# A change to a kernel

A Trainium2 kernel in raw Bass. Each change is traced through the code before it is run; then its result is given, and at the end why.

## The inputs

From the reference program:

~~~python
kernel_name = 'mk_vit_tower_cls_d2_tok_img768_r4_ea8677'
~~~

The reference program's inputs, by name, type and shape:

~~~text
x: float32 [32, 3, 96, 96]
cls_tok: float32 [1, 1, 192]
L0_tok_W: float32 [768, 192]
L0_tok_b: float32 [192]
L0_tok_positions: float32 [1, 192, 14, 14]
L0_tok_cls_embedding: float32 [1, 1, 192]
L0_attn_A_w1: float32 [192, 384]
L0_attn_A_b1: float32 [384]
L0_attn_A_w2: float32 [384, 16]
L0_attn_A_b2: float32 [16]
L0_attn_B_w1: float32 [192, 384]
L0_attn_B_b1: float32 [384]
L0_attn_B_w2: float32 [384, 16]
L0_attn_B_b2: float32 [16]
L0_attn_C_w1: float32 [192, 384]
L0_attn_C_b1: float32 [384]
L0_attn_C_w2: float32 [384, 16]
L0_attn_C_b2: float32 [16]
L0_attn_d_w1: float32 [192, 192]
L0_attn_d_b1: float32 [192]
L0_attn_d_w2: float32 [192, 192]
L0_attn_d_b2: float32 [192]
L0_attn_D_param: float32 [192]
L0_attn_log_dt: float32 [192]
L0_ffn_Wr: float32 [8, 192]
L0_ffn_Wi: float32 [8, 768, 192]
L0_ffn_bi: float32 [8, 768]
L0_ffn_Wo: float32 [8, 192, 768]
L0_ffn_bo: float32 [8, 192]
L1_attn_down_W: float32 [192, 96]
L1_attn_down_b: float32 [96]
L1_attn_up_W: float32 [96, 192]
L1_attn_up_b: float32 [192]
L1_attn_f_in_W: float32 [96, 384]
L1_attn_f_conv_w: float32 [192, 4]
L1_attn_f_conv_b: float32 [192]
L1_attn_f_xproj_W: float32 [192, 56]
L1_attn_f_dt_W: float32 [24, 192]
L1_attn_f_dt_b: float32 [192]
L1_attn_f_A_log: float32 [192, 16]
L1_attn_f_D: float32 [192]
L1_attn_f_out_W: float32 [192, 96]
L1_attn_f_ln_g: float32 [96]
L1_attn_f_ln_b: float32 [96]
L1_attn_b_in_W: float32 [96, 384]
L1_attn_b_conv_w: float32 [192, 4]
L1_attn_b_conv_b: float32 [192]
L1_attn_b_xproj_W: float32 [192, 56]
L1_attn_b_dt_W: float32 [24, 192]
L1_attn_b_dt_b: float32 [192]
L1_attn_b_A_log: float32 [192, 16]
L1_attn_b_D: float32 [192]
L1_attn_b_out_W: float32 [192, 96]
L1_attn_b_ln_g: float32 [96]
L1_attn_b_ln_b: float32 [96]
L1_ffn_router_w: float32 [8, 192]
L1_ffn_router_b: float32 [8]
L1_ffn_expert_w: float32 [8, 192, 192]
L1_ffn_expert_b: float32 [8, 192]
~~~

## The kernel

This version passes the check below. Parts that the changes do not touch are left out, as marked.

~~~python
import numpy as np
import concourse.bass as bass
from concourse import mybir
from contextlib import ExitStack
BATCH, SEQ, D = 32, 38, 192
GROUPS = 4
IMG = BATCH // GROUPS
T = IMG * SEQ
HALF = T // 2
GRID = 6
NP = GRID * GRID
KP, PDIM = 6, 128
DM, DR = 128, 64
PK = T + HALF
NSEQ = PK // SEQ
NS = 16
NC = 2
STEPS = NS // NC
# ... lines 19 to 26 stand in the diff
TILES, TW = 3, 102
# ... lines 28 to 38 left out
def _layout(widths):
    at, out = 0, {}
# ... lines 41 to 44 left out
PAD = DM + DR + 2 * DR
W128A = [
    ("tok_W", KP * D), ("posm", NP), ("posr", NP), ("tok_b", 2), ("cls_m", 2), ("cls_r", 2),
    ("log_dt", 2), ("sign", 1), ("fAlog", FEAT_BLOCKS), ("bAlog", FEAT_BLOCKS),
    ("m1_w", 1344), ("m1_b", 11), ("m2_w0", 6 * NBLK), ("m2_w1", 3 * NBLK), ("m2_b", 2),
# ... lines 50 to 56 stand in the diff
for _d in "fb":
    W128 += [(_d + "in_x", PAD), (_d + "in_z", PAD), (_d + "cw", 8), (_d + "cb", 2), (_d + "xdt", RANK), (_d + "xb", NBLK), (_d + "xc", NBLK),
             (_d + "xdt_r", RANK), (_d + "xb_r", NBLK), (_d + "xc_r", NBLK), (_d + "dtw", PAD), (_d + "dtb", 2),
# ... lines 60 to 70 left out
    def __init__(self, sem, per_group, start=0):
        self.sem, self.per_group, self.start = sem, per_group, start
    def after(self, g, k):
        return g * self.per_group + (self.start + k)
def later(signal):
    return Signal(signal.sem, signal.per_group, GROUPS * signal.per_group)
class Stage:
    pass
def vit_tower(nc, x_p, c128a, c64a, c128, c64, sel_d, ex_m, ex_r, ex_b, out_m, out_r):
    fp32, bf16, i32, u32 = mybir.dt.float32, mybir.dt.bfloat16, mybir.dt.int32, mybir.dt.uint32
    ALU, ACT, AX = mybir.AluOpType, mybir.ActivationFunctionType, mybir.AxisListType
    with ExitStack() as ctx:
        def sb(name, shape, dt=fp32):
            return ctx.enter_context(nc.sbuf_tensor(name, shape, dt))
        def sem(name):
            return ctx.enter_context(nc.semaphore(name))
        def sig(name, per_group):
            return Signal(sem(name), per_group)
        CM = sb("CM", [128, C128])
        CR = sb("CR", [128, C64])
        SELF = sb("SELF", [128, 2 * NS])
        SEL = sb("SEL", [128, 2 * NS], bf16)
# ... lines 93 to 99 stand in the diff
        neg_dt0 = sb("neg_dt0", [128, 2])
        negA = sb("negA", [128, 2 * FEAT_BLOCKS])
# ... lines 102 to 108 left out
        def cm(name, a=0, b=None, p=128, p0=0):
            buf, (at, width) = (CMA, ATA[name]) if name in ATA else (CM, AT[name])
            return buf[p0:p, at + a:at + (width if b is None else b)]
# ... lines 112 to 118 left out
        P, M, Q = Stage(), Stage(), Stage()
        L = Stage()
        FW, BW = Stage(), Stage()
# ... lines 122 to 160 left out
        HID = sb("HID", [128, 10, T])
# ... lines 162 to 164 left out
        ZS = sb("ZS", [128, PK])
# ... lines 166 to 174 stand in the diff
        KEEP = sb("KEEP", [TW, TILES, 2 * EXPERTS + 4])
# ... lines 176 to 179 left out
        block_f = sb("block_f", [TW, 5, BLOCKS])
# ... lines 181 to 189 stand in the diff
        YSUM1, PAIR1 = Q.TM[:, :], Q.OM[:, :]
# ... lines 191 to 208 left out
        DIRS = (FW, BW)
        L.Cm, L.Cr, L.VE, L.RS, L.SQm, L.SQr, L.Xm, L.Xr = P.Cm, P.Cr, P.VE, P.RS, P.SQm, P.SQr, M.Xm, M.Xr
        L.Hm, L.Hr, L.HrK, L.XrK, L.SQrK = P.Hm, P.Hr, P.HrK, M.XrK, P.SQrK
# ... lines 212 to 223 stand in the diff
        s_const = [sem(f"s_const{i}") for i in range(3)]
# ... lines 225 to 231 left out
        out_rows = [sem(f"out_rows{i}") for i in range(3)]
# ... lines 233 to 239 stand in the diff
            s.ln_centred, s.ln_squares = sig(n + "_ln_centred", 2 * count), sig(n + "_ln_squares", 2 * count)
            s.ln_log, s.ln_rstd, s.ln_x = sig(n + "_ln_log", count), sig(n + "_ln_rstd", count), sig(n + "_ln_x", count)
# ... lines 242 to 249 stand in the diff
            s.scanned, s.prod_ready, s.summed = (sig(n + x, count * STEPS) for x in ("_scanned", "_prod_ready", "_summed"))
            s.w_ready = sig(n + "_w_ready", count)
        norm_signals(P, "p", 1)
        norm_signals(M, "m", 1)
        for s, was in ((L, M), (Q, P)):
            s.ln_mean, s.ln_var, s.ln_centred, s.ln_squares = (later(x) for x in (was.ln_mean, was.ln_var, was.ln_centred, was.ln_squares))
# ... lines 256 to 267 stand in the diff
        P.work = P
# ... lines 269 to 317 left out
        def second_pass(eng, part_a, part_b):
# ... lines 319 to 321 left out
            with eng.Fori(1, GROUPS - 1) as g:
                part_a(g, g - 1)
                part_b(g, g - 1, g + 1)
            part_a(GROUPS - 1, GROUPS - 2)
# ... lines 326 to 331 stand in the diff
            return (i, p - 1) if p else (i - 1, 2)
# ... lines 333 to 336 left out
        def is_first(g):
            return isinstance(g, int) and g == 0
# ... lines 339 to 341 left out
        def _(sp):
            sp.dma_start(xp[:, :, :], x_p[0, :, :, :]).then_inc(s_x, 16)
            sp.dma_start(CMA, c128a[:, :]).then_inc(s_const[0], 16)
            sp.dma_start(CRA[0:DR, :], c64a[:, :]).then_inc(s_const[0], 16)
            for i in range(3):
                a, b = SEG128[i], SEG128[i + 1]
                sp.dma_start(CM[:, a:b], c128[:, a:b]).then_inc(s_const[i], 16)
                a, b = SEG64[i], SEG64[i + 1]
                sp.dma_start(CR[0:DR, a:b], c64[:, a:b]).then_inc(s_const[i], 16)
            sp.wait_ge(prep_pool, 2)
            zeros = slots_d.rearrange("(p j r) n -> p j (r n)", p=128, j=8)
            for j in range(8):
                sp.dma_start(zeros[:, j, :], ZERO).then_inc(s_zero, 16)
            def first(s, p, m):
                if m is not None:
                    sp.wait_ge(scan_out.sem, scan_out.after(m, 1))
                    sp.dma_start(h_md[bass.ds(m, 1), :, :].rearrange("g p t -> p (g t)"), M.Hm[:, :]).then_inc(h_stored.sem, 16)
                    sp.dma_start(h_rd[bass.ds(m, 1), :, :].rearrange("g p t -> p (g t)"), M.Hr[:, :]).then_inc(h_stored.sem, 16)
# ... lines 360 to 372 left out
            def load_block(i, p):
# ... lines 374 to 376 left out
                if not early(b, 3):
                    sp.wait_ge(t_mm.sem, t_mm.after(b - 3, 1))
                sp.dma_start(XB[:, p, :], slots_d.rearrange("(a r) n -> a r n", r=128)[bass.ds(place, 1), :, :].rearrange("a r n -> r (a n)")).then_inc(s_block[p], 16)
                if not early(b, 3):
                    sp.wait_ge(narrow_mm.sem, narrow_mm.after(b - 3, 1))
                sp.dma_start(WX[:, p, :], ex_m[bass.ds(expert, 1), :, :].rearrange("e p n -> p (e n)")).then_inc(s_weights[p], 16)
                sp.dma_start(WXR[DR:128, p, :], ex_r[bass.ds(expert, 1), :, :].rearrange("e p n -> p (e n)")).then_inc(s_weights[p], 16)
                sp.dma_start(WXB[0:1, p, :], ex_b[bass.ds(expert, 1), :, :].rearrange("e p n -> p (e n)")).then_inc(s_weights[p], 16)
            over_blocks(sp, load_block)
            def load_keep(g):
                sp.dma_start(KEEP[:, :, :].rearrange("p t n -> p (t n)"), keep_d[bass.ds(g, 1), :, :].rearrange("g p n -> p (g n)")).then_inc(keep_loaded.sem, 16)
            def load_h(g):
                sp.dma_start(M.Hm[:, :], h_md[bass.ds(g, 1), :, :].rearrange("g p t -> p (g t)")).then_inc(h_loaded.sem, 16)
                sp.dma_start(M.Hr[:, :], h_rd[bass.ds(g, 1), :, :].rearrange("g p t -> p (g t)")).then_inc(h_loaded.sem, 16)
            load_keep(0)
            sp.wait_ge(h_stored.sem, h_stored.after(GROUPS, 0))
            load_h(0)
            def load_next(g):
                sp.wait_ge(mixed.sem, mixed.after(g, TILES))
                load_keep(g + 1)
                sp.wait_ge(M.residual.sem, M.residual.after(g, 1))
                load_h(g + 1)
            def store(g):
# ... lines 400 to 411 stand in the diff
            nc.gpsimd.memset(ones_d[:, :], 1.0 / D)
# ... lines 413 to 418 left out
            def sum_step(g, c):
                pool.wait_ge(P.prod_ready.sem, P.prod_ready.after(g, c + 1))
                if c == 0:
                    nc.gpsimd.tensor_tensor(YSUM1, PR[:, c % 2, 0, :], PR[:, c % 2, 1, :], ALU.add).then_inc(P.summed.sem, 1)
                    pool.wait_ge(P.summed.sem, P.summed.after(g, c + 1))
                    pool.sem_inc(y1_added.sem, 1)
                else:
                    pool.wait_ge(y1_added.sem, y1_added.after(g, c))
                    nc.gpsimd.tensor_tensor(PAIR1, PR[:, c % 2, 0, :], PR[:, c % 2, 1, :], ALU.add).then_inc(P.summed.sem, 1)
                    pool.wait_ge(P.summed.sem, P.summed.after(g, c + 1))
                    nc.gpsimd.tensor_tensor(YSUM1, YSUM1, PAIR1, ALU.add).then_inc(y1_added.sem, 1)
# ... lines 430 to 436 left out
            def first(s, p, m):
                if s is not None:
                    pool.wait_ge(P.w_ready.sem, P.w_ready.after(s, 1))
# ... lines 440 to 455 left out
                if m is not None:
                    pool.dma_start(keep_d[bass.ds(m, 1), :, :].rearrange("g p n -> p (g n)"),
                                   KEEP[:, :, :].rearrange("p t n -> p (t n)")).then_inc(scattered.sem, 16)
# ... lines 459 to 466 stand in the diff
                pool.dma_start(outs_d.rearrange("(b r) n -> b r n", r=128)[bass.ds(b, 1), :, :].rearrange("b r n -> r (b n)"), YB[:, p, :]).then_inc(out_rows[p], 16)
# ... lines 468 to 477 left out
            def product_step(g, k, c):
# ... lines 479 to 485 stand in the diff
                                        ALU.mult).then_inc(q_product.sem, 1)
            def part_a(g, tail):
                if g is not None:
                    for c in range(QSTEPS):
# ... lines 490 to 503 left out
        def _(act):
# ... lines 505 to 507 left out
            nc.scalar.activation(dt0[:, :], cm("log_dt"), ACT.Exp).then_inc(prep_act, 1)
# ... lines 509 to 535 left out
            def copy_set(s, g, i, buf, bank, bias):
# ... lines 537 to 539 left out
                nc.scalar.activation(s.S3[:, buf, :], PS[:, bank, 0:T], ACT.Identity, **kw).then_inc(s.set_copied.sem, 1)
# ... lines 541 to 544 left out
            def ratio(s, g):
                act.wait_ge(s.gap_ready.sem, s.gap_ready.after(g, 1))
                nc.scalar.activation(s.gs[0:TW, 3, :], s.gs[0:TW, 2, :], ACT.Exp).then_inc(s.ratio_ready.sem, 1)
            def hidden(g, first, last):
                for j in range(first, last):
                    act.wait_ge(hid_mm.sem, hid_mm.after(g, j + 1))
                    dst, rows = (HID[:, j, :], 128) if j < 10 else (HIDr, DR)
                    nc.scalar.activation(dst, PS[0:rows, HIDDEN_BANKS[j], 0:T], ACT.Silu,
                                         bias=cm("m1_b", j, j + 1, p=rows)).then_inc(hid_ready.sem, 1)
            def in_copies(g, k):
                act.wait_ge(in_mm.sem, in_mm.after(g, k + 1))
                nc.scalar.activation(XS, PS[:, X_BANK, 0:PK], ACT.Copy).then_inc(in_copied.sem, 1)
                nc.scalar.activation(DIRS[k].ZS, PS[:, Z_BANK[k], 0:PK], ACT.Silu)
            def inputs(g, k):
# ... lines 559 to 561 left out
                nc.scalar.activation(s.URr[:, 0:HALF], s.CV[0:DR, T:PK], ACT.Silu)
                nc.scalar.activation(s.URr[:, HALF:T], s.CV[DR:128, T:PK], ACT.Silu).then_inc(u_ready.sem, 1)
# ... lines 564 to 575 stand in the diff
                last.then_inc(dt_raw.sem, 1)
            def softplus(g, k):
                s = DIRS[k]
                act.wait_ge(abs_dt.sem, abs_dt.after(g, k + 1))
                nc.scalar.activation(s.OM[:, :], s.TM[:, :], ACT.Exp, scale=-1.0).then_inc(exp_dt.sem, 1)
# ... lines 581 to 594 stand in the diff
                    act.wait_ge(b_times_a.sem, b_times_a.after(g, c - 1))
                    act.wait_ge(ap_ready.sem, ap_ready.after(g, c - 1))
                for h, cols in enumerate(MAIN_REST):
                    last = nc.scalar.activation(dA[:, c % 2, :, cols], PS[:, A_BANK:A_BANK + NC, cols], ACT.Exp,
                                                scale=neg_dt0[:, h:h + 1])
                last.then_inc(P.da_ready.sem, 1)
            def output(g, k):
                act.wait_ge(out_mm.sem, out_mm.after(g, k + 1))
                nc.scalar.activation(DIRS[k].YT, PS[0:BN, AFTER_BANK[k], 0:T], ACT.Copy).then_inc(out_copied.sem, 1)
# ... lines 604 to 746 left out
        def _(dve):
# ... lines 748 to 770 left out
            def scale(s, g, li):
# ... lines 772 to 789 left out
            def gates_top(s, g, bank):
                (L, q, oh1, oh2, L2, w), (m1, m2, gap, ratio, den, inv, w2, rk) = gate_views(s)
                rank = cm("rank", p=TW).unsqueeze(1).broadcast_to([TW, TILES, EXPERTS])
                dve.wait_ge(s.logits_T.sem, s.logits_T.after(g, 1))
                link(s, g, nc.vector.tensor_copy(L, PS[0:TW, bank, 0:TILES * EXPERTS].rearrange("p (t e) -> p t e", e=EXPERTS)))
                def pick(src, m, oh):
                    link(s, g, nc.vector.tensor_reduce(m, src, AX.X, ALU.max))
                    link(s, g, nc.vector.tensor_tensor(q, src, over(m), ALU.is_equal))
                    link(s, g, nc.vector.tensor_tensor(q, q, rank, ALU.mult))
                    link(s, g, nc.vector.tensor_reduce(rk, q, AX.X, ALU.max))
                    link(s, g, nc.vector.tensor_tensor(oh, q, over(rk), ALU.is_equal))
# ... lines 801 to 839 left out
            def gates_rows(s, g, bank):
                dve.wait_ge(s.gates_T.sem, s.gates_T.after(g, 1))
                nc.vector.tensor_copy(s.LW, PS[0:EXPERTS, bank, 0:T]).then_inc(s.gates_T_ready.sem, 1)
            def start_sum(s, g, bank01, bank2):
                dve.wait_ge(s.bias_mm.sem, s.bias_mm.after(g, 1))
                nc.vector.tensor_copy(s.ACC[0:TW, 0:2, :], PS[0:TW, bank01, 0:2 * D].rearrange("p (t n) -> p t n", n=D))
                nc.vector.tensor_copy(s.ACC[0:TW, 2, :], PS[0:TW, bank2, 0:D]).then_inc(s.acc_started.sem, 1)
                dve.wait_ge(s.acc_started.sem, s.acc_started.after(g, 1))
            def flat(ap, back):
                ap = ap.rearrange("p n t -> p (n t)")
                return ap[:, ::-1] if back else ap
            def scan_step(g, c):
                dve.wait_ge(P.b_bc.sem, P.b_bc.after(g, c + 1))
                nc.vector.tensor_tensor(BB[:, c % 2], P.WV[:, :].unsqueeze(1).broadcast_to([128, NC, PK]),
                                        PS[:, B_BANK:B_BANK + NC, 0:PK], ALU.mult).then_inc(P.b_read.sem, 1)
                dve.wait_ge(P.b_read.sem, P.b_read.after(g, c + 1))
                dve.wait_ge(P.da_ready.sem, P.da_ready.after(g, c + 1))
                nc.vector.tensor_tensor(BB[:, c % 2], BB[:, c % 2], dA[:, c % 2], ALU.mult).then_inc(b_times_a.sem, 1)
                dve.wait_ge(b_times_a.sem, b_times_a.after(g, c + 1))
                dve.wait_ge(ap_ready.sem, ap_ready.after(g, c + 1))
                nc.vector.tensor_tensor_scan(flat(ST, False), flat(aP[:, c % 2], False),
                                             flat(BB[:, c % 2], False), 0.0, ALU.mult, ALU.add).then_inc(P.scanned.sem, 1)
            def output_step(g, c):
                dve.wait_ge(P.scanned.sem, P.scanned.after(g, c + 1))
                dve.wait_ge(P.c_bc.sem, P.c_bc.after(g, c + 1))
# ... lines 865 to 885 stand in the diff
                    hv = seqs(Hs[:, :])
                    nc.vector.tensor_copy(hv[:, :, 0:2], cm(cls, p=rows).unsqueeze(1).broadcast_to([rows, IMG, 2]))
# ... lines 888 to 893 left out
            def first_scan_input(g):
# ... lines 895 to 903 left out
                last.then_inc(P.w_ready.sem, 1)
                dve.wait_ge(P.w_ready.sem, P.w_ready.after(g, 1))
# ... lines 906 to 952 left out
            def gated_output(g, k):
                d, s = "fb"[k], DIRS[k]
                dve.wait_ge(q_summed.sem, q_summed.after(g, (k + 1) * QSTEPS))
                for h, cols in enumerate(MAIN_REST):
                    last = nc.vector.scalar_tensor_tensor(s.TM[:, cols], s.UP[:, cols], cm(d + "Dp", h, h + 1), PS[:, Y_BANK, cols], ALU.mult, ALU.add)
                last.then_inc(y_taken.sem, 1)
                dve.wait_ge(y_taken.sem, y_taken.after(g, k + 1))
                nc.vector.tensor_tensor(s.CV[:, 0:T], s.TM[:, 0:T], s.ZS[:, 0:T], ALU.mult)
                nc.vector.tensor_tensor(s.GRr[:, 0:HALF], s.TM[0:DR, T:PK], s.ZS[0:DR, T:PK], ALU.mult)
                nc.vector.tensor_tensor(s.GRr[:, HALF:T], s.TM[DR:128, T:PK], s.ZS[DR:128, T:PK], ALU.mult).then_inc(y_gated.sem, 1)
# ... lines 963 to 1084 left out
            def combine(g):
# ... lines 1086 to 1088 left out
                last.then_inc(M.acc_started.sem, 1)
                dve.wait_ge(M.acc_started.sem, M.acc_started.after(g, 1))
# ... lines 1091 to 1101 left out
            def part_a(g, tail):
                for n in range(QSTEPS):
# ... lines 1104 to 1109 stand in the diff
                        if c == 2:
# ... lines 1111 to 1129 left out
                    if tail is not None:
# ... lines 1131 to 1135 left out
                        if c == 5:
                            scale(Q, tail, 0)
# ... lines 1138 to 1145 stand in the diff
                for n in range(QSTEPS):
# ... lines 1147 to 1152 stand in the diff
                        start_sum(Q, tail, 5, 4)
                    if nxt is not None:
                        if c == 0:
                            combine(nxt)
                        if c == 1:
                            dve.wait_ge(M.back_T.sem, M.back_T.after(nxt, 1))
# ... lines 1159 to 1173 left out
                            size_of_steps(nxt, 0)
# ... lines 1175 to 1188 stand in the diff
                    nc.vector.tensor_tensor(Om[:, :], Q.Hm[:, :], PS[:, 7, 0:T], ALU.add)
# ... lines 1190 to 1193 left out
        def _(pe):
            pe.wait_ge(prep_pool, 1)
            pe.wait_ge(blank, BLANKS + 1)
            pe.wait_ge(sel_ready, 2)
            def mm(out, lhsT, rhs, first, last):
                return nc.tensor.matmul(out, lhsT, rhs, start=first, stop=last)
# ... lines 1200 to 1244 left out
            def gates_T(s, g, bank):
                pe.wait_ge(s.gates_ready.sem, s.gates_ready.after(g, 1))
                for t, a in enumerate(STARTS):
                    at = (5 * TILES + t) * EXPERTS
                    last = nc.tensor.transpose(PS[:, bank, a:a + TW], s.gateK[0:TW, at:at + 128], cm("ident", 0, TW, p=TW))
                last.then_inc(s.gates_T.sem, 1)
            def biases(s, g, bank01, bank2, bias):
                pe.wait_ge(s.gates_T_ready.sem, s.gates_T_ready.after(g, 1))
# ... lines 1253 to 1255 left out
                last.then_inc(s.bias_mm.sem, 1)
            def back(s, g, bank_m, bank_r):
                for t, a in enumerate(STARTS):
                    nc.tensor.transpose(PS[:, bank_m, a:a + TW], s.ACC[0:TW, t, 0:DM], cm("ident", 0, TW, p=TW))
                    at = t * D + DM
                    last = nc.tensor.transpose(PS[:, bank_r, a:a + TW], s.ACCK[0:TW, at:at + 128], cm("ident", 0, TW, p=TW))
                last.then_inc(s.back_T.sem, 1)
# ... lines 1263 to 1272 left out
            def by_state(name, s):
                mm(PS[:, X_BANK, 0:T], cm(name), s.UP[:, 0:T], True, False)
                return mm(PS[:, X_BANK, 0:T], cm(name + "_r"), s.URrK, False, True)
            def project_states(g, k):
# ... lines 1277 to 1286 stand in the diff
                pe.wait_ge(y_gated.sem, y_gated.after(g, k + 1))
                contract(PS[0:BN, AFTER_BANK[k], 0:T], "fb"[k] + "out", DIRS[k].CV[:, 0:T], DIRS[k].GRrK, BN).then_inc(out_mm.sem, 1)
                pe.wait_ge(out_copied.sem, out_copied.after(g, k + 1))
                mm(PS[0:BN, AFTER_BANK[k], 0:T], ones_bn[:, :], DIRS[k].YT, True, True).then_inc(bn_mean.sem, 1)
# ... lines 1291 to 1320 stand in the diff
                if c == 0 and (k or not is_first(g)):
# ... lines 1322 to 1339 stand in the diff
                    mm(PS[0:TW, 4, col:col + DM], M.Xm[:, a:a + TW], cm("ident"), True, True)
                    last = mm(PS[0:TW, 4, col + DM:col + D], M.XrK[:, a:a + TW], cm("ident", 0, DR), True, True)
# ... lines 1342 to 1461 left out
                mm(PS[:, TURN_BANK, 128:256], XB[:, p, DR:D], cm("ident"), True, True).then_inc(t_mm.sem, 1)
# ... lines 1463 to 1495 left out
            def second_mixture(g, beside, u):
                t, j, bank = u // 4, u % 4, (4, 7)[u % 2]
                if u == 0:
                    pe.wait_ge(Q.acc_started.sem, Q.acc_started.after(g, 1))
# ... lines 1500 to 1506 left out
# ... lines 1507 to 1525 stand in the diff
# ... lines 1526 to 1533 left out
                    if tail is not None:
                        if c == 1:
                            direction_var(tail, 1)
                        if c == 2:
                            pe.wait_ge(y_sum.sem, y_sum.after(tail, 1))
                            mm(PS[:, 5, 0:T], cm("up", 0, DM, p=BN), YS[:, 0, :], True, True)
                            mm(PS[:, 4, 0:T], cm("up", DM, DM + 128, p=BN), YS[:, 0, :], True, True).then_inc(up_proj.sem, 1)
# ... lines 1541 to 1547 left out
                if tail is not None:
# ... lines 1549 to 1573 stand in the diff
                            back(M, nxt, 5, 6)
# ... lines 1575 to 1579 left out
                        if c == 3:
                            pe.wait_ge(L.ln_x.sem, L.ln_x.after(nxt, 1))
                            both(PS[0:BN, 5, 0:T], L, cm("down"), cr("down")).then_inc(bott_mm.sem, 1)
                            pe.wait_ge(bott_ready.sem, bott_ready.after(nxt, 1))
                            project_half(0, 0)
                            project_half(0, 1).then_inc(in_mm.sem, 1)
                    if tail is not None:
# ... lines 1587 to 1594 left out
# ... lines 1595 to 1601 stand in the diff
    return a.reshape(a.shape[0], -1)
def _main_rest(v):
    v = np.asarray(v).reshape(D, -1)
# ... lines 1605 to 1610 left out
def _state_columns(parts):
    rows = parts[0].shape[0]
# ... lines 1613 to 1616 left out
def _arrays(inp):
    I = {k: np.asarray(v) for k, v in inp.items()}
# ... lines 1619 to 1622 left out
    def put(name, a):
        a = _rows(a)
        buf, (at, width) = (c128a, ATA[name]) if name in ATA else (c128, AT[name])
        assert a.shape[1] == width, (name, a.shape, width)
        buf[0:a.shape[0], at:at + width] = a
# ... lines 1628 to 1630 left out
        buf, (at, width) = (c64a, ATRA[name]) if name in ATRA else (c64, ATR[name])
# ... lines 1632 to 1640 left out
    put("posr", pos[DM:D])
    put("tok_b", _main_rest(I["L0_tok_b"]))
    cls = np.stack([I["cls_tok"][0, 0], I["L0_tok_cls_embedding"][0, 0]], axis=1)
# ... lines 1644 to 1653 stand in the diff
    a = "L0_attn_"
    put_both("m1_w", np.concatenate([I[a + n + "_w1"] for n in "ABCd"], axis=1))
    b1 = np.concatenate([I[a + n + "_b1"] for n in "ABCd"])
# ... lines 1657 to 1688 left out
    for d in "fb":
        p = b + d + "_"
        put(d + "in_x", with_blanks(I[p + "in_W"][:, 0:D]))
        put(d + "in_z", with_blanks(I[p + "in_W"][:, D:2 * D]))
        put(d + "cw", _main_rest(I[p + "conv_w"]))
        put(d + "cb", _main_rest(I[p + "conv_b"]))
# ... lines 1695 to 1705 stand in the diff
        put(d + "out_r", ow[:, 1])
        put(d + "lng", np.stack([I[p + "ln_g"], I[p + "ln_b"]], axis=1))
    put_both("er_w", I["L1_ffn_router_w"].T)
# ... lines 1709 to 1724 left out
    both = np.concatenate([got["out_m"], got["out_r"]], axis=1).reshape(GROUPS, D, IMG, SEQ)
    return np.ascontiguousarray(both.transpose(0, 2, 3, 1).reshape(BATCH, SEQ, D))
~~~

## The check

Each version is built for the chip and then run in the instruction-level simulator with its race detector on. The run must end, and the outputs must be finite and agree with the reference within bounds. A version can fail by a data race, a semaphore race, a deadlock, NaN or inf, wrong values, a read of memory that it has not written, or a refusal by the build. The simulator fills memory that was never written with NaN and refuses most reads of bytes that still belong to an earlier tile.

## Change 1, to the kernel above

~~~diff
--- before.py
+++ after.py
@@ -19,8 +19,10 @@
 FB = 128 // NS
 QB = 2
 MAIN_BLOCKS, FEAT_BLOCKS = DM // FB, D // FB
+REST_BLOCKS = FEAT_BLOCKS - MAIN_BLOCKS
 QSTEPS = FEAT_BLOCKS // QB
-HOOKS = {0: 0, 1: 1, 3: 2, 4: 3, 6: 4, 7: 5, 9: 6, 10: 7}
+SLOTS = 4
+HOOKS = {0: 0, 1: 1, 2: 2, 3: 3, 5: 4, 6: 5, 7: 6, 8: 7}
 EXPERTS, FFN = 8, 768
 FT = FFN // 128
 BN, RANK = 96, 24
@@ -50,7 +52,7 @@
     ("d_b2", 2), ("D0", 2),
 ]
 W128 = [
-    ("ident", 128), ("gsum", 2 * 128 - FB), ("d_w2", PAD), ("rank", EXPERTS),
+    ("ident", 128), ("gsum", 128 + MAIN_BLOCKS - 1), ("gsumr", 128 + DR + REST_BLOCKS - 1), ("d_w2", PAD), ("rank", EXPERTS),
     ("r_w", EXPERTS), ("eoff", EXPERTS), ("blk", CAP_BLOCKS), ("below", EXPERTS * EXPERTS), ("bid", BLOCKS), ("tri", TW),
     ("down", BN), ("down_b", 1), ("up", D), ("up_b", 2),
 ]
@@ -93,7 +95,6 @@
         ones_d = sb("ones_d", [128, 128])
         ones_bn = sb("ones_bn", [BN, BN])
         eps_col = sb("eps_col", [128, 1])
-        EACH = sb("EACH", [128, DM * NS])
         posb_m = sb("posb_m", [128, NP])
         posb_r = sb("posb_r", [DR, NP])
         dt0 = sb("dt0", [128, 2])
@@ -166,9 +167,9 @@
         YS = sb("YS", [BN, 2, T])
         Om = sb("Om", [128, T])
         Or = sb("Or", [DR, T])
-        dA = sb("dA", [128, 2, NC, PK])
+        dAK, BBK = (sb(x, [128, SLOTS * QB * T]) for x in ("dA", "BB"))
+        dA, BB = (x[:, 0:2 * NC * PK].rearrange("p (a n k) -> p a n k", a=2, n=NC) for x in (dAK, BBK))
         aP = sb("aP", [128, 2, NC, PK])
-        BB = sb("BB", [128, 2, NC, PK])
         PR = sb("PR", [128, 2, NC, PK])
         STK = sb("ST", [128, 2 * QB * T])
         ST = STK[:, 0:NC * PK].rearrange("p (n k) -> p n k", n=NC)
@@ -181,9 +182,8 @@
         tab_rows = sb("tab_rows", [1, BLOCKS], i32)
         tab_expert = sb("tab_expert", [1, BLOCKS], i32)
         XT = sb("XT", [128, 3, 2, 128])
-        def by_block(buf):
-            return buf.rearrange("p a n k -> p (a n k)")[:, 0:2 * QB * T].rearrange("p (a b t) -> p a b t", a=2, b=QB)
-        dAq, BBq, PRq = (by_block(x[:, :, :, :]) for x in (dA, BB, PR))
+        dAq, BBq = (x[:, :].rearrange("p (a b t) -> p a b t", a=SLOTS, b=QB) for x in (dAK, BBK))
+        PRq = PR[:, :, :, :].rearrange("p a n k -> p (a n k)")[:, 0:2 * QB * T].rearrange("p (a b t) -> p a b t", a=2, b=QB)
         STq = STK[:, :].rearrange("p (a b t) -> p a b t", a=2, b=QB)
         passed = BB[0:TW, :, :, :].rearrange("p a n k -> p (a n k)")[:, 0:2 * BLOCKS * EXPERTS].rearrange("p (a b e) -> p a b e", a=2, e=EXPERTS)
         BASE = Q.UP
@@ -212,12 +212,13 @@
         HBm, HBr = HID[:, 0, :], HID[0:DR, 1, :]
         PS = ctx.enter_context(nc.psum_tensor("PS", [128, 8, 512], fp32))
         B_BANK, C_BANK, A_BANK = 0, 2, 5
-        W_BANK, DT_BANK, Y_BANK = 0, 2, 3
+        Y_BANK = 3
         HIDDEN_BANKS = (4, 4, 4, 4, 7, 4, 4, 7, 4, 4, 7)
         HIDDEN_BEFORE = (None, 0, 1, 2, None, 3, 5, 4, 6, 8, None)
         X_BANK, Z_BANK, AFTER_BANK = 6, (5, 7), (7, 5)
         slots_d = nc.dram_tensor("slots_d", [EXPERTS * CAP_BLOCKS * 128, D], fp32, kind="Internal").ap()
         outs_d = nc.dram_tensor("outs_d", [BLOCKS * 128, D], fp32, kind="Internal").ap()
+        rows_d = nc.dram_tensor("rows_d", [2, 2, D, T], fp32, kind="Internal").ap()
         h_md = nc.dram_tensor("h_md", [GROUPS, DM, T], fp32, kind="Internal").ap()
         h_rd = nc.dram_tensor("h_rd", [GROUPS, DR, T], fp32, kind="Internal").ap()
         keep_d = nc.dram_tensor("keep_d", [GROUPS, TW, TILES * (2 * EXPERTS + 4)], fp32, kind="Internal").ap()
@@ -233,7 +234,7 @@
         h_loaded, keep_loaded, gathered = sig("h_loaded", 32), sig("keep_loaded", 16), sig("gathered", 16 * 2 * TILES)
         stored, out_free = sig("stored", 32), sig("out_free", 1)
         sel_ready, prep_pool, prep_act = sem("sel_ready"), sem("prep_pool"), sem("prep_act")
-        blank, each_ready = sem("blank"), sem("each_ready")
+        blank = sem("blank")
         BLANKS = 20
         def norm_signals(s, n, count):
             s.ln_mean, s.ln_var = sig(n + "_ln_mean", count), sig(n + "_ln_var", count)
@@ -242,8 +243,7 @@
         def gate_signals(s, n):
             s.logits_mm, s.logits_ready, s.logits_T = sig(n + "_logits_mm", 1), sig(n + "_logits_ready", 1), sig(n + "_logits_T", 1)
             s.gap_ready, s.ratio_ready = sig(n + "_gap_ready", 1), sig(n + "_ratio_ready", 1)
-            s.gates_ready, s.gates_T, s.gates_T_ready = sig(n + "_gates_ready", 1), sig(n + "_gates_T", 1), sig(n + "_gates_T_ready", 1)
-            s.bias_mm, s.acc_started, s.back_T = sig(n + "_bias_mm", 1), sig(n + "_acc_started", 1), sig(n + "_back_T", 1)
+            s.acc_started, s.back_T = sig(n + "_acc_started", 1), sig(n + "_back_T", 1)
         def scan_signals(s, n, count):
             s.set_mm, s.set_copied, s.set_ready = sig(n + "_set_mm", 2), sig(n + "_set_copied", 4), sig(n + "_set_ready", 2)
             s.b_bc, s.c_bc, s.da_ready, s.b_read = (sig(n + x, count * STEPS) for x in ("_b_bc", "_c_bc", "_da_ready", "_b_read"))
@@ -256,12 +256,14 @@
             s.ln_log, s.ln_rstd, s.ln_x = later(was.ln_log), later(was.ln_rstd), later(was.ln_x)
         gate_signals(M, "m")
         gate_signals(Q, "q")
+        Q.gates_ready, Q.gates_T, Q.gates_T_ready, Q.bias_mm = (sig("q_" + x, 1) for x in ("gates_ready", "gates_T", "gates_T_ready", "bias_mm"))
         scan_signals(P, "p", 1)
         Q.w_ready = sig("q_w_ready", 2)
-        w_spread, w_read = sig("w_spread", 2 * QSTEPS), sig("w_read", 2 * QSTEPS)
-        dt_spread, decay_ready = sig("dt_spread", 2 * FEAT_BLOCKS), sig("decay_ready", 2 * FEAT_BLOCKS)
+        rows_written = sig("rows_written", 2 * 96)
+        landed = [sig(f"landed{i}", 2 * 32 * QSTEPS // SLOTS) for i in range(SLOTS)]
+        b_times_w, decay_ready = sig("b_times_w", 2 * QSTEPS), sig("decay_ready", 2 * QSTEPS)
         q_scanned, q_product, q_summed = (sig(x, 2 * QSTEPS) for x in ("q_scanned", "q_product", "q_summed"))
-        b_mm, b_copied, c_mm, c_copied, y_taken = (sig(x, 2) for x in ("b_mm", "b_copied", "c_mm", "c_copied", "y_taken"))
+        bc_mm, bc_copied, y_taken = sig("bc_mm", 4), sig("bc_copied", 4), sig("y_taken", 2)
         P.residual, M.residual, Q.residual = sig("p_residual", 1), sig("m_residual", 1), sig("q_residual", 1)
         P.chain, M.chain, Q.chain = sig("p_chain", 6), sig("m_chain", M_CHAIN), sig("q_chain", 19)
         PREP.chain, NORM.chain = sig("prep_chain", 16), sig("norm_chain", 2)
@@ -326,6 +328,8 @@
             part_b(GROUPS - 1, GROUPS - 2, None)
             part_a(None, GROUPS - 1)
             part_b(None, GROUPS - 1, None)
+        def landings(k, c):
+            return k * (QSTEPS // SLOTS) + c // SLOTS + 1
         def follower(i, p):
             return (i, p + 1) if p < 2 else (i + 1, 0)
         def previous(i, p):
@@ -400,12 +404,44 @@
                 sp.wait_ge(final.sem, final.after(g, 1))
                 sp.dma_start(out_m[bass.ds(g, 1), :, :].rearrange("g p t -> p (g t)"), Om[:, :]).then_inc(stored.sem, 16)
                 sp.dma_start(out_r[bass.ds(g, 1), :, :].rearrange("g p t -> p (g t)"), Or[:, :]).then_inc(stored.sem, 16)
+            def store_end(g):
                 sp.wait_ge(stored.sem, stored.after(g, 32))
                 sp.sem_inc(out_free.sem, 1)
-            for g in range(GROUPS - 1):
-                load_next(g)
+            def write_rows(g, k):
+                sp.wait_ge(Q.w_ready.sem, Q.w_ready.after(g, k + 1))
+                for kind, x in enumerate((DIRS[k].DL, DIRS[k].WV)):
+                    sp.dma_start(rows_d[k, kind, 0:DM, :], x[:, 0:T]).then_inc(rows_written.sem, 16)
+                    sp.dma_start(rows_d[k, kind, DM:D, 0:HALF], x[0:DR, T:PK]).then_inc(rows_written.sem, 16)
+                    sp.dma_start(rows_d[k, kind, DM:D, HALF:T], x[DR:128, T:PK]).then_inc(rows_written.sem, 16)
+                sp.wait_ge(rows_written.sem, rows_written.after(g, 96 * (k + 1)))
+            def read_rows(g, k, c):
+                n, slot = k * QSTEPS + c, c % SLOTS
+                if n >= SLOTS or not is_first(g):
+                    sp.wait_ge(q_scanned.sem, q_scanned.after(g, n - SLOTS + 1))
+                for kind, ring in enumerate((dAq, BBq)):
+                    rows, per, j = rows_d[k, kind, 0:DM, :], MAIN_BLOCKS, c * QB
+                    if j >= MAIN_BLOCKS:
+                        rows, per, j = rows_d[k, kind, DM:D, :], REST_BLOCKS, j - MAIN_BLOCKS
+                    rows = rows.rearrange("(i j) t -> i j t", j=per)[:, j:j + QB, :].rearrange("i j t -> i (j t)")
+                    sp.dma_start(ring[:, slot].rearrange("p b t -> p (b t)"),
+                                 rows.unsqueeze(0).broadcast_to([NS, FB, QB * T])).then_inc(landed[slot].sem, 16)
+            load_next(0)
             for g in range(GROUPS):
+                write_rows(g, 0)
+                for c in range(QSTEPS):
+                    read_rows(g, 0, c)
+                    if c == 7 and g >= 2:
+                        store(g - 2)
+                if g >= 2:
+                    store_end(g - 2)
+                write_rows(g, 1)
+                for c in range(QSTEPS):
+                    read_rows(g, 1, c)
+                if g + 2 < GROUPS:
+                    load_next(g + 1)
+            for g in range(GROUPS - 2, GROUPS):
                 store(g)
+                store_end(g)
         @block.gpsimd
         def _(pool):
             pool.sem_inc(out_free.sem, 1)
@@ -459,8 +495,6 @@
                     pool.wait_ge(scattered.sem, scattered.after(m, SCATTERS))
                     pool.sem_inc(scatter_free.sem, 1)
             first_pass(pool, first)
-            nc.gpsimd.tensor_copy(EACH[:, :].rearrange("p (f n) -> p f n", n=NS),
-                                  cm("ident").unsqueeze(2).broadcast_to([128, DM, NS])).then_inc(each_ready, 1)
             def store_block(i, p):
                 b = 3 * i + p
                 pool.wait_ge(y_copied.sem, y_copied.after(b, 1))
@@ -479,7 +513,7 @@
                 n = k * QSTEPS + c
                 pool.wait_ge(q_scanned.sem, q_scanned.after(g, n + 1))
                 if c == 0:
-                    pool.wait_ge(c_copied.sem, c_copied.after(g, k + 1))
+                    pool.wait_ge(bc_copied.sem, bc_copied.after(g, 2 * k + 2))
                 if n >= 2 or not is_first(g):
                     pool.wait_ge(q_summed.sem, q_summed.after(g, n - 1))
                 nc.gpsimd.tensor_tensor(PRq[:, c % 2], STq[:, c % 2], DIRS[k].Cw.unsqueeze(1).broadcast_to([128, QB, T]),
@@ -564,12 +598,12 @@
             def projected(g, k):
                 act.wait_ge(dt24_mm.sem, dt24_mm.after(g, k + 1))
                 nc.scalar.activation(DT24, PS[0:RANK, Z_BANK[k], 0:T], ACT.Copy).then_inc(dt24_ready.sem, 1)
-                act.wait_ge(b_mm.sem, b_mm.after(g, k + 1))
-                nc.scalar.activation(DIRS[k].Bw, PS[:, X_BANK, 0:T], ACT.Copy).then_inc(b_copied.sem, 1)
+                act.wait_ge(bc_mm.sem, bc_mm.after(g, 2 * k + 1))
+                nc.scalar.activation(DIRS[k].Bw, PS[:, X_BANK, 0:T], ACT.Copy).then_inc(bc_copied.sem, 1)
             def raw_steps(g, k):
                 d = "fb"[k]
-                act.wait_ge(c_mm.sem, c_mm.after(g, k + 1))
-                nc.scalar.activation(DIRS[k].Cw, PS[:, X_BANK, 0:T], ACT.Copy).then_inc(c_copied.sem, 1)
+                act.wait_ge(bc_mm.sem, bc_mm.after(g, 2 * k + 2))
+                nc.scalar.activation(DIRS[k].Cw, PS[:, X_BANK, 0:T], ACT.Copy).then_inc(bc_copied.sem, 1)
                 act.wait_ge(dt_mm.sem, dt_mm.after(g, k + 1))
                 for h, cols in enumerate(MAIN_REST):
                     last = nc.scalar.activation(DIRS[k].DL[:, cols], PS[:, Z_BANK[k], cols], ACT.Identity, bias=cm(d + "dtb", h, h + 1))
@@ -581,14 +615,12 @@
                 act.wait_ge(exp_dt.sem, exp_dt.after(g, k + 1))
                 nc.scalar.activation(LZ, s.OM[:, :], ACT.Ln, bias=1.0).then_inc(log_dt_ready.sem, 1)
             def q_decay(g, k, c):
-                n = k * QSTEPS + c
-                if n >= 2 or not is_first(g):
-                    act.wait_ge(q_scanned.sem, q_scanned.after(g, n - 1))
+                slot = c % SLOTS
+                act.wait_ge(landed[slot].sem, landed[slot].after(g, 32 * landings(k, c)))
                 for i in range(QB):
                     j = k * FEAT_BLOCKS + c * QB + i
-                    act.wait_ge(dt_spread.sem, dt_spread.after(g, j + 1))
-                    nc.scalar.activation(dAq[:, c % 2, i, :], PS[:, DT_BANK, 0:T], ACT.Exp,
-                                         scale=negA[:, j:j + 1]).then_inc(decay_ready.sem, 1)
+                    last = nc.scalar.activation(dAq[:, slot, i, :], dAq[:, slot, i, :], ACT.Exp, scale=negA[:, j:j + 1])
+                last.then_inc(decay_ready.sem, 1)
             def p_decay(g, c):
                 act.wait_ge(a_bc.sem, a_bc.after(g, c + 1))
                 if c >= 2:
@@ -865,21 +897,25 @@
                 if c >= 2:
                     dve.wait_ge(P.summed.sem, P.summed.after(g, c - 1))
                 nc.vector.tensor_tensor(PR[:, c % 2], ST, PS[:, C_BANK:C_BANK + NC, 0:PK], ALU.mult).then_inc(P.prod_ready.sem, 1)
+            def b_product(g, k, c):
+                slot = c % SLOTS
+                if c == 0:
+                    dve.wait_ge(bc_copied.sem, bc_copied.after(g, 2 * k + 1))
+                dve.wait_ge(landed[slot].sem, landed[slot].after(g, 32 * landings(k, c)))
+                nc.vector.tensor_tensor(BBq[:, slot], BBq[:, slot], DIRS[k].Bw.unsqueeze(1).broadcast_to([128, QB, T]),
+                                        ALU.mult).then_inc(b_times_w.sem, 1)
             def direction_step(g, k, c):
-                s, n, back = DIRS[k], k * QSTEPS + c, k == 1
+                n, slot, back = k * QSTEPS + c, c % SLOTS, k == 1
                 if c == 0:
-                    dve.wait_ge(b_copied.sem, b_copied.after(g, k + 1))
-                dve.wait_ge(w_spread.sem, w_spread.after(g, n + 1))
-                if n >= 2 or not is_first(g):
-                    dve.wait_ge(q_scanned.sem, q_scanned.after(g, n - 1))
-                nc.vector.tensor_tensor(BBq[:, c % 2], PS[:, W_BANK:W_BANK + QB, 0:T],
-                                        s.Bw.unsqueeze(1).broadcast_to([128, QB, T]), ALU.mult).then_inc(w_read.sem, 1)
-                dve.wait_ge(w_read.sem, w_read.after(g, n + 1))
-                dve.wait_ge(decay_ready.sem, decay_ready.after(g, k * FEAT_BLOCKS + (c + 1) * QB))
+                    b_product(g, k, 0)
+                if c + 1 < QSTEPS:
+                    b_product(g, k, c + 1)
+                dve.wait_ge(b_times_w.sem, b_times_w.after(g, n + 1))
+                dve.wait_ge(decay_ready.sem, decay_ready.after(g, n + 1))
                 if n >= 2 or not is_first(g):
                     dve.wait_ge(q_product.sem, q_product.after(g, n - 1))
-                nc.vector.tensor_tensor_scan(flat(STq[:, c % 2], back), flat(dAq[:, c % 2], back),
-                                             flat(BBq[:, c % 2], back), 0.0, ALU.mult, ALU.add).then_inc(q_scanned.sem, 1)
+                nc.vector.tensor_tensor_scan(flat(STq[:, c % 2], back), flat(dAq[:, slot], back),
+                                             flat(BBq[:, slot], back), 0.0, ALU.mult, ALU.add).then_inc(q_scanned.sem, 1)
             def tokens(g):
                 for k in range(2):
                     Hs, rows, pos, cls, bank = ((P.Hm, 128, posb_m, "cls_m", 7), (P.Hr, DR, posb_r, "cls_r", 4))[k]
@@ -1104,6 +1140,8 @@
                     c = HOOKS.get(n)
                     if g is not None:
                         direction_step(g, 0, n)
+                    if tail is not None and n == 0:
+                        gated_output(tail, 1)
                     if tail is not None:
                         if c == 1:
                             output_centre(tail, 1)
@@ -1138,8 +1176,6 @@
                         if c == 7:
                             gates_weights(Q, tail)
                             assert links[Q] == Q.chain.per_group, ("Q", links[Q])
-                if g is not None:
-                    gated_output(g, 0)
                 if tail is not None:
                     gates_rows(Q, tail, 5)
             def part_b(g, tail, nxt):
@@ -1147,6 +1183,8 @@
                     c = HOOKS.get(n)
                     if g is not None:
                         direction_step(g, 1, n)
+                        if n == 0:
+                            gated_output(g, 0)
                     if tail is not None and c is not None and c >= 2:
                         second_mixture(tail, 2 * c - 4)
                     if tail is not None and c == 0:
@@ -1175,14 +1213,12 @@
                         if c == 7:
                             steps(nxt, 0)
                     if g is not None:
-                        if c == 0:
+                        if c == 1:
                             output_centre(g, 0)
                         if c == 2:
                             output_norm(g, 0)
                     if tail is not None and c is not None and c >= 2:
                         second_mixture(tail, 2 * c - 3)
-                if g is not None:
-                    gated_output(g, 1)
                 if tail is not None:
                     dve.wait_ge(Q.back_T.sem, Q.back_T.after(tail, 1))
                     dve.wait_ge(out_free.sem, out_free.after(tail, 1))
@@ -1277,10 +1313,10 @@
                 d, s = "fb"[k], DIRS[k]
                 pe.wait_ge(u_ready.sem, u_ready.after(g, k + 1))
                 contract(PS[:, Z_BANK[k], 0:T], d + "xdt", s.UP[:, 0:T], s.URrK, 128).then_inc(dt24_mm.sem, 1)
-                by_state(d + "xb", s).then_inc(b_mm.sem, 1)
+                by_state(d + "xb", s).then_inc(bc_mm.sem, 1)
             def project_steps(g, k):
-                pe.wait_ge(b_copied.sem, b_copied.after(g, k + 1))
-                by_state("fb"[k] + "xc", DIRS[k]).then_inc(c_mm.sem, 1)
+                pe.wait_ge(bc_copied.sem, bc_copied.after(g, 2 * k + 1))
+                by_state("fb"[k] + "xc", DIRS[k]).then_inc(bc_mm.sem, 1)
                 pe.wait_ge(dt24_ready.sem, dt24_ready.after(g, k + 1))
                 packed(PS[:, Z_BANK[k], :], "fb"[k] + "dtw", DT24K).then_inc(dt_mm.sem, 1)
             def direction_out(g, k):
@@ -1291,30 +1327,6 @@
             def direction_var(g, k):
                 pe.wait_ge(bn_squares.sem, bn_squares.after(g, k + 1))
                 mm(PS[0:BN, AFTER_BANK[k], 0:T], ones_bn[:, :], Q.SQm[0:BN, :], True, True).then_inc(bn_var.sem, 1)
-            def feature_rows(bank, x, j):
-                def pick(at):
-                    return EACH[:, at * NS:(at + FB) * NS]
-                if j < MAIN_BLOCKS:
-                    return mm(PS[:, bank, 0:T], pick(j * FB), x[:, 0:T], True, True)
-                at = (j - MAIN_BLOCKS) * FB
-                mm(PS[:, bank, 0:HALF], pick(at), x[:, T:PK], True, True)
-                return mm(PS[:, bank, HALF:T], pick(DR + at), x[:, T:PK], True, True)
-            def spread_dt(g, k, j):
-                n = k * FEAT_BLOCKS + j
-                if n or not is_first(g):
-                    pe.wait_ge(decay_ready.sem, decay_ready.after(g, n))
-                feature_rows(DT_BANK, DIRS[k].DL, j).then_inc(dt_spread.sem, 1)
-            def spread_w(g, k, c):
-                n = k * QSTEPS + c
-                if n or not is_first(g):
-                    pe.wait_ge(w_read.sem, w_read.after(g, n))
-                for i in range(QB):
-                    last = feature_rows(W_BANK + i, DIRS[k].WV, c * QB + i)
-                last.then_inc(w_spread.sem, 1)
-            def spread_step(g, k, c):
-                spread_dt(g, k, c * QB)
-                spread_w(g, k, c)
-                spread_dt(g, k, c * QB + 1)
             def sum_step(g, k, c):
                 n = k * QSTEPS + c
                 pe.wait_ge(q_product.sem, q_product.after(g, n + 1))
@@ -1322,18 +1334,14 @@
                     pe.wait_ge(y_taken.sem, y_taken.after(g, k))
                 for i in range(QB):
                     j, x = c * QB + i, PRq[:, c % 2, i, :]
-                    def into(at):
-                        return cm("gsum", 128 - FB - at, 2 * 128 - FB - at)
                     if j < MAIN_BLOCKS:
-                        last = mm(PS[:, Y_BANK, 0:T], into(j * FB), x, j == 0, j == MAIN_BLOCKS - 1)
+                        at = MAIN_BLOCKS - 1 - j
+                        last = mm(PS[:, Y_BANK, 0:T], cm("gsum", at, at + 128), x, j == 0, j == MAIN_BLOCKS - 1)
                     else:
-                        at = (j - MAIN_BLOCKS) * FB
-                        mm(PS[:, Y_BANK, T:PK], into(at), x[:, 0:HALF], j == MAIN_BLOCKS, False)
-                        last = mm(PS[:, Y_BANK, T:PK], into(DR + at), x[:, HALF:T], False, j == FEAT_BLOCKS - 1)
+                        at = FEAT_BLOCKS - 1 - j
+                        mm(PS[:, Y_BANK, T:PK], cm("gsumr", DR + at, DR + at + 128), x[:, 0:HALF], j == MAIN_BLOCKS, False)
+                        last = mm(PS[:, Y_BANK, T:PK], cm("gsumr", at, at + 128), x[:, HALF:T], False, j == FEAT_BLOCKS - 1)
                 last.then_inc(q_summed.sem, 1)
-            def scan_start(g, k):
-                pe.wait_ge(Q.w_ready.sem, Q.w_ready.after(g, k + 1))
-                spread_step(g, k, 0)
             def token_rows(g, tiles):
                 for t in tiles:
                     a, col = STARTS[t], t % 2 * D
@@ -1507,19 +1515,15 @@
                 mm(PS[0:TW, bank, 0:2 * D], Q.XrK[:, a:a + TW], cr("ew", 2 * j * D, 2 * (j + 1) * D), False, True).then_inc(lin_mm.sem, 1)
             def part_a(g, tail):
                 if g is not None:
-                    scan_start(g, 0)
-                if tail is not None:
-                    sum_step(tail, 1, QSTEPS - 1)
-                if g is not None:
                     project_half(1, 0)
                 if tail is not None:
                     pe.wait_ge(final.sem, final.after(tail, 0))
                 if g is not None:
                     project_half(1, 1).then_inc(in_mm.sem, 1)
+                if tail is not None:
+                    sum_step(tail, 1, QSTEPS - 1)
                 for n in range(QSTEPS):
                     c = HOOKS.get(n)
-                    if g is not None and n + 1 < QSTEPS:
-                        spread_step(g, 0, n + 1)
                     if tail is not None:
                         if c == 0:
                             direction_out(tail, 1)
@@ -1549,25 +1553,22 @@
                     gates_T(Q, tail, 5)
             def part_b(g, tail, nxt):
                 if g is not None:
-                    scan_start(g, 1)
                     sum_step(g, 0, QSTEPS - 1)
                 if tail is not None:
                     biases(Q, tail, 5, 4, cm("eb"))
                 for n in range(QSTEPS):
                     c = HOOKS.get(n)
-                    if g is not None and n + 1 < QSTEPS:
-                        spread_step(g, 1, n + 1)
                     if g is not None:
                         if c == 0:
                             direction_out(g, 0)
-                        if c == 1:
-                            direction_var(g, 0)
                     if nxt is not None and c == 5:
                         project_steps(nxt, 0)
                     if tail is not None and c is not None and 2 <= c < STEPS - 1:
                         second_mixture(tail, g, 2 * c - 2)
                     if g is not None and n:
                         sum_step(g, 1, n - 1)
+                    if g is not None and c == 1:
+                        direction_var(g, 0)
                     if nxt is not None:
                         if c == 0:
                             pe.wait_ge(mixed.sem, mixed.after(nxt, TILES))
@@ -1595,7 +1596,6 @@
                 if tail is not None:
                     pe.wait_ge(lin_acc.sem, lin_acc.after(tail, TILES * EXPERTS))
                     back(Q, tail, 7, 4)
-            pe.wait_ge(each_ready, 1)
             second_pass(pe, part_a, part_b)
 def _rows(a):
     a = np.asarray(a)
@@ -1644,10 +1644,11 @@
     put("cls_m", cls[0:DM])
     put("cls_r", cls[DM:D])
     put("ident", np.eye(128, dtype=np.float32))
-    gsum = np.zeros((FB, NS, 2 * 128 - FB), np.float32)
-    for i in range(FB):
-        gsum[i, :, 128 - FB + i] = 1.0
-    put("gsum", gsum.reshape(128, -1))
+    for name, per, lead in (("gsum", MAIN_BLOCKS, 0), ("gsumr", REST_BLOCKS, DR)):
+        ones = np.zeros((NS, FB, 128 + lead + per - 1), np.float32)
+        for i in range(FB):
+            ones[:, i, lead + per - 1 + i * per] = 1.0
+        put(name, ones.reshape(128, -1))
     put("log_dt", _main_rest(I["L0_attn_log_dt"]))
     row = np.arange(128) % 32
     put("sign", np.where(row < NS, -1.0, 1.0).astype(np.float32)[:, None])
@@ -1695,11 +1696,11 @@
         xw = _main_zero(I[p + "xproj_W"])
         for h, tail in enumerate(("", "_r")):
             put(d + "xdt" + tail, xw[:, h, 0:RANK])
-            put(d + "xb" + tail, np.tile(xw[:, h, RANK:RANK + NS], (1, FB)))
-            put(d + "xc" + tail, np.tile(xw[:, h, RANK + NS:], (1, FB)))
+            put(d + "xb" + tail, np.repeat(xw[:, h, RANK:RANK + NS], FB, axis=1))
+            put(d + "xc" + tail, np.repeat(xw[:, h, RANK + NS:], FB, axis=1))
         put(d + "dtw", with_blanks(I[p + "dt_W"]))
         put(d + "dtb", _main_rest(I[p + "dt_b"]))
-        put(d + "Alog", I[p + "A_log"].reshape(FEAT_BLOCKS, FB, NS).transpose(1, 2, 0).reshape(128, FEAT_BLOCKS))
+        put(d + "Alog", np.concatenate([a.reshape(FB, -1, NS).transpose(2, 0, 1).reshape(128, -1) for a in (I[p + "A_log"][0:DM], I[p + "A_log"][DM:D])], axis=1))
         put(d + "Dp", _main_rest(I[p + "D"]))
         ow = _main_zero(I[p + "out_W"])
         put(d + "out", ow[:, 0])
~~~

### Trace

1. The hunks in order.
 - Constants: REST_BLOCKS = 24 - 16 = 8, SLOTS = 4, new HOOKS.
 - W128: gsum is 143 wide, gsumr 199.
 - EACH is removed. dAK and BBK are 2432 floats each, with the old views on the first 1824. dAq and BBq have four slots; PRq keeps two.
 - W_BANK and DT_BANK go; rows_d is added.
 - Signals: rows_written, landed[4], b_times_w, a decay_ready per step, and bc_mm/bc_copied merged.
 - sp: write_rows, read_rows, and stores interleaved with loads.
 - Pool: bc_copied wait. ACT: merged signals, and decay in place.
 - DVE: b_product, new direction_step, and gated_output moved behind the next scan.
 - PE: spread code and scan_start are removed, sum_step is moved, new gsum windows.
 - Host: gsum, gsumr, xb, xc, Alog.

2. Space and shapes. The growth is 2*608 + 94 = 1310 floats against 2048 freed by EACH, so the total falls. `PRq` needs 2*2*304 = 1216 of 1824 floats. `passed` still lies on the first part of BBK.

3. Is the feature order consistent? The source is `(i j) t` with per = 16, broadcast over NS outside i, so partition p = 8n + i holds feature 16i + j. `np.repeat(..., FB)` puts state n at 8n + i. Alog transposed (2,0,1) gives row 8n + i, column j. The gsum one is at 15 + 16i and the window starts at 15 - j, so the output row is 16i + j. For gsumr the one is at 71 + 8i. Window DR + (7 - j') gives 8i + j', and window 7 - j' gives 64 + 8i + j'. These match the packed rest rows.

4. Do the ring counts agree? landed has 2*32*12/4 = 192 per group. landings(0,0) = 1, (0,11) = 3, (1,0) = 4, (1,11) = 6, and 6*32 = 192. Each use adds two DMAs of 16, and both consumers wait for 32 more. Refill n = 4 waits for q_scanned 1; n = 12 waits for 9, so scan 8 has freed slot 0; n = 23 waits for 20. In group 1, n = 0 waits for 24 - 3 = 21, so scan 20 has freed slot 0. The refill's increments therefore follow both waits on the earlier fill, and a full count never mixes two fills.

5. Is rows_d safe? Six writes of 16 give 96, awaited in full before a read is issued, as the Trainium skill's DMA page requires of a DMA that reads what another wrote. Writing rows_d[0] for g+1 follows the wait for q_scanned(g,20), which covers all twelve k = 0 reads. Writing rows_d[1] follows read_rows(g,0,11), which waited for q_scanned(g,8) and so for all of g-1. DL and WV are read only after w_ready, and those reads end before landed can rise.

6. Do decay and product meet the scan? ACT waits for landed, writes dAq in place, and increments on its second activation. DVE waits for decay_ready n+1 and b_times_w n+1. b_product(c+1) runs before scan c, in another slot. ST slot n%2 waits for q_product n-1, so product n-2 is done.

7. Does moving gated_output close a cycle? direction_step(g,1,0) needs q_product(g,11), that is product 10, and rows of k = 1, whose w_ready comes in part_a. Then gated_output(g,0) waits for q_summed 12. PE issues sum_step(g,0,11) at the start of part_b, and product 11 needs scan 11 and q_summed 10, that is sums 0 to 9, which PE issued in part_a. PE takes y_taken at n = 1, after DVE's n = 0. No cycle appears; part_a has the same form.

8. Stores and loads. store(g-2) waits for final(g-2), produced in part_b(g-1), before the scans of g are needed. final of g-1 needs out_free g: the initial one plus stores 0..g-2, and store_end(g-2) stands before write_rows(g,1). load_next(g+1) waits for work done in part_b(g). No cycle.

9. Waits removed with the spread code. scan_start began `pe.wait_ge(Q.w_ready.sem, Q.w_ready.after(g, k + 1))`. In part_a it stood before `project_half(1, 0)`; now that call is the first PE work. What did the wait protect? For k = 0 it followed DVE's WV, which depends on softplus, hence on ACT's raw_steps. raw_steps first does `nc.scalar.activation(DIRS[k].Cw, PS[:, X_BANK, 0:T], ACT.Copy)`, a read of bank 6.

10. Which bank does project_half(1,0) write? The body is left out. The two halves together feed in_copies, which reads X_BANK = 6 and Z_BANK[1] = 7. Between them stands `pe.wait_ge(final.sem, final.after(tail, 0))`, and final reads `PS[:, 7, 0:T]`. The half needing that wait is the Z half, so half 0 writes bank 6. Can the body hold a group wait? Calls are `project_half(0, 0)` and `project_half(1, 0)`, with no g, so it cannot form `after(g, ...)`.

11. Steady state: is the order kept by something else? With a tail, PE ends part_b on `lin_acc.after(tail, TILES * EXPERTS)`. DVE's last mixture there comes after `steps(nxt, 0)`, which depends on dt_raw and so on the earlier Cw copy, ACT being strict FIFO. In part_b(0,None,1), sum_step(0,1,10) at n = 11 waits for product 10, thus for late decays on ACT. Their position against raw_steps is left out, but an order is plausible there.

12. First entry: part_a(0,None) must follow a part_b with g None, tail None and nxt 0; the second_pass lines are left out, but nothing else prepares group 0. There PE at c = 5 runs project_steps(0,0): it waits for bc_copied 1 (Bw), writes C into bank 6, incrementing bc_mm to 2, waits for dt24_ready, which ACT raised before the Bw copy, and writes dt into bank 5. Neither wait covers the Cw copy. At n = 7..11 g and tail are None, so no sum_step and no lin_acc wait is taken. PE then enters part_a(0,None), where the final wait is skipped, and writes bank 6 through project_half(1,0).

13. ACT meanwhile waits for bc_mm 2 and reads bank 6 into Cw, raising bc_copied to 2. On PE the only printed bc_copied wait is for 2k+1. The Trainium skill's PSUM page says TensorE writing and ScalarE reading one bank and quadrant together raises a collision, without arbitration. Even apart in time, nothing printed orders the overwrite after the read. An unseen wait among the nxt lines of part_b could close it, but none is printed.

14. The counterpart for k = 1: project_half(0,0) at c = 3 comes after sum_step(g,1,2), which waits for q_product, and product_step(g,1,0) waited for bc_copied 2k+2 = 4. That one closes. direction_out(g,0) on bank 7 waits for y_gated, raised after scan (g,1,0), so the dt copy from bank 7 is past.

15. Remaining doubt: the broadcast DMA pairs a [128, 608] destination with a [16, 8, 608] source. Element counts agree; the Trainium skill does not say whether the builder accepts it. Weighing all, values, ring counts and cycles close. The open fault is the lost w_ready wait before project_half(1,0), met at group 0: a PE write of PSUM bank 6 unordered with ACT's Cw read. The forecast is a data race.

Verdict before the run: it fails with a data race (chance of passing: 27 in 100).

### Result

The version failed with a data race.

~~~text
PsumBankConflict: PSUM bank conflict (core 0): Activation READ(PS) and the earlier PE WRITE(PS) both use PSUM bank 6, partitions 0-31, and nothing orders them: the earlier instruction is PE instruction #1481 and engine Activation is only synchronized with PE instructions through #1475.
Prior Instruction I-6133 :  PE Matmult out=[dt.float32@PS_set+3376:[[4096, 128], [1, 152]]] in=[dt.float32@HB_set+152:[[304, 96], [1, 152]], dt.float32@CM_set+3164:[[6501, 96], [1, 128]]] start_tensor_calc=False stop_tensor_calc=True tile_size=(128, 128) tile_position=(0, 0) 
Current Instruction I-2091 : ACT Activation wait:S[bc_mm]>=2 out=[dt.float32@q_V_set:[[304, 128], [1, 304]]] in=[dt.float32@PS_set+3072:[[4096, 128], [1, 304]], 0, 1, 0] func=ActivationFunctionType.Copy  update:S[bc_copied]++1
~~~

## Trying a fix

Steps 9, 10, 12 and 13 found it: PE #1481 writes PS+3376, bank 6, in `project_half(1, 0)`; ACT I-2091 reads PS+3072 into `Cw`, ordered only through #1475. Restoring the k = 0 `w_ready` wait there supplies the order; step 14 clears k = 1.

~~~diff
--- before.py
+++ after.py
@@ -1516,4 +1516,5 @@
             def part_a(g, tail):
                 if g is not None:
+                    pe.wait_ge(Q.w_ready.sem, Q.w_ready.after(g, 1))
                     project_half(1, 0)
                 if tail is not None:
~~~

`w_ready` for k = 0 follows softplus and both earlier ACT copies, of C from bank 6 and dt from bank 5, so the PE write comes last. DVE raises it in `steps(nxt, 0)` at n = 8 of part_b, needing nothing from PE's part_a, so no cycle appears. No space or count changes. The main risk is a second conflict that this one hid, such as the moved `gated_output(tail, 1)` reading `ZS` against ACT's left-out `in_copies` placement. Chance of passing: 72 in 100.

The patched version passed the check.

The run confirms the restored wait at every entry of `part_a` with a group; the patched version was not run on a chip. It cures the fault with more order than bank 6 needs: `w_ready` also follows softplus and DVE's `WV`, so PE gives up overlap with those. That `steps(nxt, 0)` raises `w_ready` after softplus, and that ACT runs `raw_steps` before softplus, was inferred, since those lines are left out. No second printed place needs mending.

## Why change 1 failed

Two engines that use one PSUM bank and quadrant must be ordered, since the hardware does not arbitrate: the rule is in the message and on the Trainium skill's PSUM page. Before change 1, the wait in `scan_start(g, 0)` kept the Cw copy ahead of `project_half(1, 0)`. A chip could raise the collision or put wrong values in `Cw`. How often the two overlap there is not run.

The trace in hindsight. The forecast was right. Steps 9, 12 and 13 decided it: the removed `w_ready` wait, the first entry with no tail, and the missing wait on the second `bc_copied` increment. Step 10 inferred bank 6 from callers because the body is left out, and address 3376 confirms it. Step 12 rested on left-out lines of `second_pass`; `bc_mm>=2` fits group 0, k = 0. Step 13's doubt about an unseen wait is settled by the message. Step 15's doubt about the broadcast DMA is settled too, since the kernel built. Step 14 still stands: product 12 waits for `bc_copied` 4, and PE waits for that product before `project_half(0, 0)`. The patched version adds no wait there and passed.

To carry over. When work is deleted from an engine, list each wait it held and find which accesses by other engines, to PSUM banks or to SBUF, that wait also ordered before the engine's later work. Check the first trip too, where the tail's waits are skipped.
